# A change to a kernel

A Trainium2 kernel in raw Bass for eight cores. Each change is traced through the code before it is run; then its result is given, and at the end why.

## The inputs

From the reference program:

~~~python
kernel_name = 'mk_seq_postln_d1_jaxref_1024_e2a92d'
~~~

The reference program's inputs, by name, type and shape, before any split over the cores:

~~~text
L0_attn_x: float32 [1, 16384, 1024]
L0_attn_time_mix_k: float32 [1, 1, 1024]
L0_attn_time_mix_v: float32 [1, 1, 1024]
L0_attn_time_mix_r: float32 [1, 1, 1024]
L0_attn_time_decay: float32 [16, 64]
L0_attn_time_first: float32 [16, 64]
L0_attn_Wk: float32 [1024, 1024]
L0_attn_Wv: float32 [1024, 1024]
L0_attn_Wr: float32 [1024, 1024]
L0_attn_Wo: float32 [1024, 1024]
L0_attn_ln_g: float32 [1024]
L0_attn_ln_b: float32 [1024]
L0_ffn_gate_w: float32 [8, 1024]
L0_ffn_w_up: float32 [8, 2048, 1024]
L0_ffn_w_down: float32 [8, 1024, 2048]
L0_ffn_expert_bias: float32 [8]
~~~

## The kernel

This version passes the check below. Parts that the changes do not touch are left out, as marked.

~~~python
import contextlib
import numpy as np
import concourse.bass as bass
import concourse.mybir as mybir
from concourse.bass_utils import run_bass_kernel_spmd
F32 = mybir.dt.float32
BF16 = mybir.dt.bfloat16
I32 = mybir.dt.int32
U8 = mybir.dt.uint8
AF = mybir.ActivationFunctionType
ALU = mybir.AluOpType
AX = mybir.AxisListType
NCORES = 8
C = 1024
KC = 8
TC = 2048
WARM = 512
TT = 512
NT = 1 + TC // TT
NE = 8
HID = 2048
HC = HID // 128
LN_EPS = 1e-5
NEG = -1e30
NSUB = TC // 128
QE = 8192
NSLOT = 8
RING = 8
NRE = 4
NYB = 8
NPAIR = 23
SPLIT = 12
NBLK = 2 * NPAIR
ORDER = [u for i in range(SPLIT) for u in (i, NPAIR - 1 - i)][:NPAIR]
assert sorted(ORDER) == list(range(NPAIR))
FIRST = [2 * _n for _n in range(NPAIR + 1)]
NLIST = NPAIR
CST = {}
_n = 0
for _name, _w in (("tmk", 8), ("tmv", 8), ("tmr", 8), ("td", 8), ("tf", 8), ("g", 8), ("b", 8),
                  ("gate", 64), ("ident", 128), ("eb", 32), ("pri", 32), ("ebase", 32),
                  ("p", 1), ("sub", 16), ("iota", 128), ("k256", 64), ("lt", 72), ("eq", 8), ("j", 1), ("j1", 1),
                  ("iota1", NBLK), ("erow", 128), ("wrow", 16), ("e2k", 8)):
    CST[_name] = (_n, _n + _w)
    _n += _w
CSTW = _n
class Signal:
    def __init__(self, sem, known):
        self.sem = sem
        self.known = known
        self.found = {}
        self.n = 0
    def up(self, *event, step=1):
        self.n += step
        self.found[event] = self.n
        return self.sem, step
    def at(self, *event):
        return self.known[event] if self.known is not None else 1
def view(t, first, *dims, partitions=128):
    return bass.AP(t, first, [[t.shape[1], partitions], *[list(d) for d in dims]])
SIGNALS = ("p_k", "p_v", "p_r", "p_stat", "p_wo", "p_round", "p_logit", "p_rank", "p_setup", "p_count", "p_tok",
           "p_up", "p_dn", "p_xt",
           "a_dec", "a_k", "a_osq", "a_cvec", "a_setup", "a_sq", "a_root", "a_x1b", "a_x1", "a_gt", "a_score",
           "a_relu", "a_xt", "a_ss", "a_sd", "a_out",
           "v_tm", "v_mixk", "v_mixv", "v_mixr", "v_kv", "v_scan", "v_state", "v_wkv", "v_o",
           "v_gb", "v_wo", "v_st", "v_z", "v_ln", "v_mask", "v_pre", "v_dst", "v_hot", "v_tok", "v_tab", "v_fin", "v_h", "v_yb",
           "v_z1", "v_z2", "v_nm", "v_set",
           "g_d", "g_x")
LOADS = ("d_cst", "d_cstb", "d_wk", "d_wv", "d_wr", "d_wo", "d_x", "d_x1",
         "d_xr0", "d_xr1", "d_xr2", "d_xr3", "d_x1in", "d_out", "d_y")
def build_once(known):
    nc = bass.Bass("TRN2", target_bir_lowering=False)
    xt_d = nc.dram_tensor("xt", [NT, 128, KC * (TT + 1)], F32, kind="ExternalInput").ap()
    xr_d = nc.dram_tensor("xr", [TC, C], F32, kind="ExternalInput").ap()
    wk_d = nc.dram_tensor("wk", [128, KC * C], F32, kind="ExternalInput").ap()
    wv_d = nc.dram_tensor("wv", [128, KC * C], F32, kind="ExternalInput").ap()
    wr_d = nc.dram_tensor("wr", [128, KC * C], F32, kind="ExternalInput").ap()
    wo_d = nc.dram_tensor("wo", [128, KC * C], F32, kind="ExternalInput").ap()
    wx_d = nc.dram_tensor("wx", [NE * 16 * 128, QE // 4], F32, kind="ExternalInput").ap()
    cst_d = nc.dram_tensor("cst", [128, CSTW], F32, kind="ExternalInput").ap()
    cstb_d = nc.dram_tensor("cstb", [128, 384], F32, kind="ExternalInput").ap()
    out_d = nc.dram_tensor("out", [TC, C], F32, kind="ExternalOutput").ap()
    x1_d = nc.dram_tensor("x1", [TC, C], BF16, kind="Internal").ap()
    y_d = nc.dram_tensor("y", [NBLK * 128, C], BF16, kind="Internal").ap()
    st = contextlib.ExitStack()
    with st:
        def sb(name, shape, dt):
            return st.enter_context(nc.sbuf_tensor(name, shape, dt))
        W8 = sb("W8", [128, NSLOT * QE * 2], U8)
        XTN = KC * (TT + 1)
        F8 = sb("F8", [128, 4 * XTN + 6 * 8192 + 4096], U8)
        CONST = sb("CONST", [128, CSTW], F32)
        CONSTB = sb("CONSTB", [128, 384], BF16)
        DEC = sb("DEC", [128, KC], F32)
        STATE = sb("STATE", [128, KC], F32)
        SMALL = sb("SMALL", [128, 96], F32)
        MASK1 = sb("MASK1", [128, NSUB * NE], BF16)
        MASK2 = sb("MASK2", [128, NSUB * NE], BF16)
        PRE = sb("PRE", [128, 32], BF16)
        CUM = sb("CUM", [128, NE], BF16)
        BOTH = sb("BOTH", [128, 32], BF16)
        D1 = sb("D1", [128, NSUB], F32)
        D2 = sb("D2", [128, NSUB], F32)
        LOI = sb("LOI", [128, 16], I32)
        HILO = sb("HILO", [128, 16], F32)
        TOKS = sb("TOKS", [128, 256], F32)
        HIGH = sb("HIGH", [128, 8 * 128], BF16)
        PI1 = sb("PI1", [128, NSUB], I32)
        PI2 = sb("PI2", [128, NSUB], I32)
        WW1 = sb("WW1", [128, NSUB], F32)
        WW2 = sb("WW2", [128, NSUB], F32)
        RT = sb("RT", [128, 320], F32)
        EX = sb("EX", [128, 112], F32)
        TOK = sb("TOK", [128, 128], F32)
        ONEHOT = sb("ONEHOT", [128, NBLK], F32)
        IDX = sb("IDX", [128, NBLK], I32)
        GROUP = sb("GROUP", [128, 2 * NPAIR], F32)
        LASTS = sb("LASTS", [128, 6 * NSUB], F32)
        def c(name, a=0, b=None):
            lo, hi = CST[name]
            return CONST[:, lo + a:(hi if b is None else lo + b)]
        TRI = CONSTB[:, 0:128]
        ONEB = CONSTB[:, 128:256]
        IDB = CONSTB[:, 256:384]
        IDF = c("ident")
        SL = 2 * QE
        SLOT = [W8[:, i * SL:(i + 1) * SL].bitcast(BF16) for i in range(NSLOT)]
        WKT, WVT, WRT, WOT = [w.rearrange("p (k m) -> p k m", k=KC) for w in SLOT[0:4]]
        O = W8[:, 4 * SL:4 * SL + 8192].bitcast(BF16).rearrange("p (k t) -> p k t", k=KC)
        OSQ = W8[:, 4 * SL + 8192:5 * SL].bitcast(BF16).rearrange("p (k t) -> p k t", k=KC)
        GB = W8[:, 3 * SL + 8192:3 * SL + 12288].bitcast(F32).rearrange("p (k m) -> p k m", k=KC)
        SUMS = W8[:, 3 * SL + 12288:4 * SL].bitcast(F32)
        PICKG, PICKB, ONES = [W8[:, 3 * SL + 6144 + 512 * i:3 * SL + 6656 + 512 * i].bitcast(F32) for i in range(3)]
        ZX = W8[:, 5 * SL:6 * SL].bitcast(F32).rearrange("p (j c) -> p j c", j=4)
        X1B = W8[:, 6 * SL:6 * SL + 8192].bitcast(BF16).rearrange("p (n c) -> p n c", n=4)
        GT = W8[:, 6 * SL + 8192:6 * SL + 12288].bitcast(F32).rearrange("p (k t) -> p k t", k=KC)
        LOW = W8[:, 6 * SL + 12288:7 * SL].bitcast(BF16).rearrange("p (n r) -> p n r", n=8)
        WOS = W8[:, 5 * SL:7 * SL].bitcast(F32).rearrange("p (k m) -> p k m", k=KC)
        KB, KV, A, D = [[W8[:, 7 * SL + 4096 * n + 2048 * i:7 * SL + 4096 * n + 2048 * (i + 1)].bitcast(F32)
                         for i in range(2)] for n in range(4)]
        XT = F8[:, 0:4 * XTN].bitcast(F32).rearrange("p (k t) -> p k t", k=KC)
        MK, MV, MR = [[F8[:, 4 * XTN + (2 * i + b) * 8192:4 * XTN + (2 * i + b + 1) * 8192].bitcast(BF16)
                       .rearrange("p (k t) -> p k t", k=KC) for b in range(2)] for i in range(3)]
        CV = F8[:, 4 * XTN + 49152:4 * XTN + 53248].bitcast(F32)
        MEANW = CV
        XG = F8[:, 0:16384].bitcast(BF16).rearrange("p (n c) -> p n c", n=RING)
        XTT = [F8[:, 16384 + 4096 * i:20480 + 4096 * i].bitcast(BF16).rearrange("p (k t) -> p k t", k=KC)
               for i in range(2)]
        HT = [F8[:, 24576 + 8192 * i:32768 + 8192 * i].bitcast(BF16).rearrange("p (k t) -> p k t", k=HC)
              for i in range(2)]
        RE = [F8[:, 40960 + 1024 * i:41984 + 1024 * i].bitcast(BF16) for i in range(NRE)]
        YB = [F8[:, 45056 + 2048 * i:47104 + 2048 * i].bitcast(BF16) for i in range(NYB)]
        WIDX = F8[:, 61440:61440 + 64 * NPAIR].bitcast(I32)
        JUNK = F8[:, 40960:45056].bitcast(BF16)
        YA = W8[:, 4 * SL:8 * SL].bitcast(BF16).rearrange("p (n c) -> p n c", n=2 * NSUB)
        X1L = [F8[:, o:o + 2048].bitcast(BF16) for o in [2048 * i for i in range(12)] + [32768 + 2048 * i for i in range(4)]]
        OUT = W8[:, 0:4 * SL].bitcast(F32).rearrange("p (n c) -> p n c", n=NSUB)
        U = [st.enter_context(nc.psum_tensor(f"U{i}", [128, 1024], F32)) for i in range(4)]
        P = [U[i // 2][:, (i % 2) * 512:(i % 2) * 512 + 512] for i in range(8)]
        PB = [p.bitcast(BF16) for p in P]
        sg = {s: Signal(st.enter_context(nc.semaphore(s)), known and known[s]) for s in SIGNALS}
        sem = {s: st.enter_context(nc.semaphore(s)) for s in LOADS}
        wsem = [st.enter_context(nc.semaphore(f"w{i}")) for i in range(NSLOT)]
        gsem = [st.enter_context(nc.semaphore(f"rows{s}")) for s in range(RING)]
        ysem = [st.enter_context(nc.semaphore(f"y{i}")) for i in range(NYB)]
        tsem = [st.enter_context(nc.semaphore(f"ya{i}")) for i in range(NSUB)]
        xrsem = [sem["d_xr0"], sem["d_xr1"], sem["d_xr2"], sem["d_xr3"]]
        def up(name, *event):
            return sg[name].up(*event)
        def at(name, *event):
            return sg[name].sem, sg[name].at(*event)
        def down_bank(n, half, b):
            return 5 + (4 * n + 2 * half + b) % 3
        V, S, T_, G, SY = nc.vector, nc.scalar, nc.tensor, nc.gpsimd, nc.sync
        blk = st.enter_context(nc.Block())
        LAST = NT - 1
        @blk.tensor
        def _(eng):
            def project(bank, w, x, mc):
                for kc in range(KC):
                    ins = T_.matmul(P[bank], w[:, kc, mc * 128:(mc + 1) * 128], x[:, kc, :],
                                    start=(kc == 0), stop=(kc == KC - 1))
                return ins
            def gate_round(t, m, bank):
                j, half = divmod(m, 2)
                eng.wait_ge(*at("a_x1", t, j))
                for i in range(4):
                    k = half * 4 + i
                    ins = T_.transpose(P[bank][:, i * 128:(i + 1) * 128],
                                       ZX[:, j, k * 128:(k + 1) * 128], IDF)
                ins.then_inc(*up("p_round", t, m))
            def logits(t, j):
                eng.wait_ge(*at("a_gt", t, 2 * j + 1))
                if t > 1 and j == 0:
                    eng.wait_ge(*at("a_score", t - 1))
                    eng.wait_ge(*at("v_dst", t - 1, "d"))
                for k in range(KC):
                    ins = T_.matmul(P[7][:, j * 8:(j + 1) * 8], GT[:, k, :],
                                    c("gate", k * 8, k * 8 + 8),
                                    start=(k == 0), stop=(k == KC - 1))
                ins.then_inc(*up("p_logit", t, j))
            def rank(t):
                eng.wait_ge(*at("v_pre", t))
                eng.wait_ge(*at("a_score", t))
                T_.matmul(P[7][:, 64:96], TRI, BOTH[:, :], start=True, stop=False)
                T_.matmul(P[7][:, 64:96], ONEB, PRE[:, :], start=False, stop=True
                          ).then_inc(*up("p_rank", t))
            def tokens(t):
                eng.wait_ge(*at("v_hot", t, "s"))
                for i in range(8):
                    ins = T_.matmul(P[1][:, 0:256], HIGH[:, i * 128:(i + 1) * 128], LOW[:, i, :],
                                    start=(i == 0), stop=(i == 7))
                ins.then_inc(*up("p_tok", t))
            def fold(mc):
                if mc == 0:
                    eng.wait_ge(sem["d_wo"], 16)
                    eng.wait_ge(*at("v_gb"))
                if mc < 4:
                    for kc in (2 * mc, 2 * mc + 1):
                        for n in range(2):
                            ins = T_.matmul(P[6 + n], GB[:, kc, :], WOS[:, kc, n * 512:(n + 1) * 512],
                                            start=(kc == 0), stop=(kc == KC - 1))
                    if mc == 3:
                        ins.then_inc(*up("p_setup", "sums"))
                elif mc in (5, 6):
                    eng.wait_ge(*at("a_setup", "sums" if mc == 5 else "mean"))
                    for n in range(2):
                        ins = T_.matmul(P[6 + n], PICKG if mc == 5 else PICKB, SUMS[:, n * 512:(n + 1) * 512],
                                        start=True, stop=True)
                    ins.then_inc(*up("p_setup", "g" if mc == 5 else "b"))
            def attention(t):
                b = t % 2
                for mc in range(KC):
                    if mc == 0:
                        eng.wait_ge(sem["d_wk"], 16)
                        eng.wait_ge(*at("v_mixk", t, KC - 1))
                    if t > 3 and mc == 1:
                        eng.wait_ge(*at("v_tok", t - 3))
                    if mc >= 2:
                        eng.wait_ge(*at("a_k", t, mc - 2))
                    elif t > 0:
                        eng.wait_ge(*at("a_k", t - 1, KC - 2 + mc))
                    if t > 1 and mc == 0:
                        eng.wait_ge(*at("v_st", t - 1, "mean"))
                    project(mc % 2, WKT, MK[b], mc).then_inc(*up("p_k", t, mc))
                    if mc == 0:
                        eng.wait_ge(sem["d_wv"], 16)
                        eng.wait_ge(*at("v_mixv", t, KC - 1))
                    if mc >= 2:
                        eng.wait_ge(*at("v_kv", t, mc - 2))
                    elif t > 0:
                        eng.wait_ge(*at("v_kv", t - 1, KC - 2 + mc))
                    if t > 1 and mc == 0:
                        eng.wait_ge(*at("v_z", t - 1, 2))
                    project(2 + mc % 2, WVT, MV[b], mc).then_inc(*up("p_v", t, mc))
                    if t > 0:
                        if mc == 0:
                            eng.wait_ge(sem["d_wr"], 16)
                            eng.wait_ge(*at("v_mixr", t, KC - 1))
                        if mc >= 2:
                            eng.wait_ge(*at("v_o", t, mc - 2))
                        if t > 1 and mc == 0:
                            eng.wait_ge(*at("v_z", t - 1, 3))
                        project(4 + mc % 2, WRT, MR[b], mc).then_inc(*up("p_r", t, mc))
                    if t == 1:
                        fold(mc)
                    if t > 1:
                        if mc > 0:
                            eng.wait_ge(*at("a_gt", t - 1, mc - 1))
                        if mc in (2, 4, 6):
                            logits(t - 1, mc // 2 - 1)
                        gate_round(t - 1, mc, 6)
                    if t > 2 and mc == 1:
                        rank(t - 2)
            def stats(t):
                eng.wait_ge(*at("v_o", t, KC - 1))
                eng.wait_ge(*at("a_osq", t, KC - 1))
                if t == 1:
                    eng.wait_ge(sem["d_cstb"], 16)
                for j in range(4):
                    for i, src in enumerate((O, OSQ)):
                        for kc in range(KC):
                            ins = T_.matmul(P[0][:, 2 * j + i:2 * j + i + 1],
                                            src[:, kc, j * 128:(j + 1) * 128], ONEB[:, 0:1],
                                            start=(kc == 0), stop=(kc == KC - 1))
                ins.then_inc(*up("p_stat", t))
            def out_proj(t):
                if t == 1:
                    eng.wait_ge(*at("v_wo", KC - 1))
                for j in range(4):
                    if j >= 2:
                        eng.wait_ge(*at("v_z", t, j - 2))
                    for n in range(2):
                        for kc in range(KC):
                            ins = T_.matmul(P[2 + 2 * (j % 2) + n], O[:, kc, j * 128:(j + 1) * 128],
                                            WOT[:, kc, n * 512:(n + 1) * 512],
                                            start=(kc == 0), stop=(kc == KC - 1))
                    ins.then_inc(*up("p_wo", t, j))
            attention(0)
            for t in range(1, NT):
                attention(t)
                if t > 1:
                    logits(t - 1, 3)
                stats(t)
                if t > 2:
                    tokens(t - 2)
                out_proj(t)
            rank(LAST - 1)
            for m in range(8):
                bank = (0, 2, 6)[m % 3]
                if m >= 3:
                    eng.wait_ge(*at("a_gt", LAST, m - 3))
                elif bank == 2:
                    eng.wait_ge(*at("v_z", LAST, 2))
                elif bank == 0:
                    eng.wait_ge(*at("v_st", LAST, "mean"))
                gate_round(LAST, m, bank)
                if m in (3, 5, 7):
                    logits(LAST, m // 2 - 1)
# ... lines 320 to 332 left out
            def rows_t(blk):
                eng.wait_ge(gsem[blk % RING], 16 * (blk // RING + 1))
                if blk >= 1:
                    eng.wait_ge(*at("a_xt", blk - 1))
                for k in range(KC):
                    ins = T_.transpose(PB[4][:, k * 128:(k + 1) * 128],
                                       XG[:, blk % RING, k * 128:(k + 1) * 128], IDB)
                ins.then_inc(*up("p_xt", blk))
            def weights(n, quarter):
                q = 4 * (n % 2) + quarter
                eng.wait_ge(wsem[q], 16 + 64 * (n // 2))
                return SLOT[q]
            def up_half(n, half):
# ... lines 346 to 348 left out
                for j in range(4 * half, 4 * half + 4):
                    if j >= 4:
                        eng.wait_ge(*at("a_relu", n, j - 4))
                    elif n > 0:
                        eng.wait_ge(*at("a_relu", n - 1, HC // 2 - 4 + j))
                    for hb in (2 * j, 2 * j + 1):
# ... lines 355 to 359 left out
            def down_half(n, half):
                w = weights(n, 2 + half).rearrange("p (k m) -> p k m", k=HC)
                for b in range(2):
                    if 4 * n + 2 * half + b >= 3:
                        eng.wait_ge(*at("v_yb", 4 * n + 2 * half + b - 3))
                    for k in range(HC):
                        ins = T_.matmul(P[down_bank(n, half, b)], HT[n % 2][:, k, b * 128:(b + 1) * 128],
                                        w[:, k, :], start=(k == 0), stop=(k == HC - 1))
                    ins.then_inc(*up("p_dn", n, b, half))
# ... lines 369 to 383 left out
        def _(eng):
            def mix(t, kc, name, dst, tm):
                if kc == 0 and t >= 2:
                    eng.wait_ge(*at({"v_mixk": "p_k", "v_mixv": "p_v", "v_mixr": "p_r"}[name], t - 2, KC - 1)) \
                        if not (name == "v_mixr" and t == 2) else None
                eng.wait_ge(*at("g_d", t, kc))
                V.scalar_tensor_tensor(dst[t % 2][:, kc, :], D[kc % 2], c(tm, kc, kc + 1),
                                       XT[:, kc, 0:TT], ALU.mult, ALU.add
                                       ).then_inc(*up(name, t, kc))
            def mixes(t, kc, which):
                if "k" in which:
                    mix(t, kc, "v_mixk", MK, "tmk")
                if "v" in which:
                    mix(t, kc, "v_mixv", MV, "tmv")
                if "r" in which and t > 0:
                    mix(t, kc, "v_mixr", MR, "tmr")
            def chain(t, mc):
# ... lines 401 to 410 left out
                V.tensor_tensor_scan(A[i], view(DEC, mc, [0, TT]), KV[i],
                                     STATE[:, mc:mc + 1] if t > 0 else 0.0, ALU.mult, ALU.add
                                     ).then_inc(*up("v_scan", t, mc))
                if nxt:
# ... lines 415 to 423 left out
                if t > 0:
                    if t > 1 and mc == 0:
                        eng.wait_ge(*at("p_wo", t - 1, 3))
                    eng.wait_ge(*at("v_wkv", t, mc))
# ... lines 428 to 430 left out
            def fold():
                eng.wait_ge(*at("a_setup", "mean"))
                eng.wait_ge(*at("p_setup", "b"))
                for kc in range(KC):
                    V.scalar_tensor_tensor(WOT[:, kc, :], WOS[:, kc, :], c("g", kc, kc + 1), MEANW,
                                           ALU.mult, ALU.subtract).then_inc(*up("v_wo", kc))
# ... lines 437 to 450 left out
            def zed(t, j):
                eng.wait_ge(*at("p_wo", t, j))
                eng.wait_ge(*at("g_x", t, j))
                V.scalar_tensor_tensor(ZX[:, j, :], U[1 + j % 2][:, :], RSTD0[:, j:j + 1], ZX[:, j, :],
                                       ALU.mult, ALU.add, accum_out=SMALL[:, 32 + j:33 + j]
                                       ).then_inc(*up("v_z", t, j))
            def norm1(t, j):
                s_, ss, mean, var, std, rstd, nmr, sq = [SMALL[:, 32 + 4 * i + j:33 + 4 * i + j]
                                                         for i in range(8)]
                eng.wait_ge(*at("v_z", t, j))
                V.tensor_scalar(mean, s_, 1.0 / C, None, ALU.mult).then_inc(*up("v_ln", t, j, "m"))
                eng.wait_ge(*at("a_sq", t, j))
                eng.wait_ge(*at("v_ln", t, j, "m"))
                V.tensor_tensor(sq, mean, mean, ALU.mult).then_inc(*up("v_ln", t, j, "sq"))
                V.tensor_scalar(var, ss, 1.0 / C, LN_EPS, ALU.mult, ALU.add
                                ).then_inc(*up("v_ln", t, j, "e"))
                eng.wait_ge(*at("v_ln", t, j, "e"))
                V.tensor_tensor(var, var, sq, ALU.subtract).then_inc(*up("v_ln", t, j, "v"))
            def norm1b(t, j):
                s_, ss, mean, var, std, rstd, nmr, sq = [SMALL[:, 32 + 4 * i + j:33 + 4 * i + j]
                                                         for i in range(8)]
                eng.wait_ge(*at("a_root", t, j))
                V.reciprocal(rstd, std).then_inc(*up("v_ln", t, j, "r"))
                eng.wait_ge(*at("v_ln", t, j, "r"))
                V.scalar_tensor_tensor(nmr, mean, -1.0, rstd, ALU.mult, ALU.mult
                                       ).then_inc(*up("v_ln", t, j, "n"))
            SC = RT[:, 0:32]
            BI, EQ, PR, B2, DD, TM, TN = [RT[:, 32 * i:32 * i + 32] for i in range(1, 8)]
            M1, F1 = RT[:, 256:260], RT[:, 260:264]
            def by_e(a):
                return a.rearrange("p (j e) -> p j e", j=4)
            def spread(a, first, n=NE, j=4):
                return view(a, first, [1, j], [0, n])
# ... lines 484 to 496 left out
            def masks(t):
# ... lines 498 to 512 left out
                for j in range(1, 5):
                    dst = PRE[:, 8 * j:8 * j + 8] if j < 4 else CUM[:, :]
                    ins = V.tensor_tensor(dst, PRE[:, 8 * j - 8:8 * j], BOTH[:, 8 * j - 8:8 * j],
                                          ALU.add)
                    if j < 4:
                        ins.then_inc(*up("v_mask", t, "p", j))
                        eng.wait_ge(*at("v_mask", t, "p", j))
                    else:
                        ins.then_inc(*up("v_pre", t))
                for i, (m, ww) in enumerate(((MASK1, WW1), (MASK2, WW2))):
# ... lines 523 to 527 left out
            def places(t):
# ... lines 529 to 543 left out
                V.tensor_scalar(LOI[:, 8:16], LOI[:, 0:8], 127, None, ALU.bitwise_and
                                ).then_inc(*up("v_dst", t, "and"))
                eng.wait_ge(*at("v_dst", t, "and"))
                V.tensor_copy(HILO[:, 0:8], LOI[:, 8:16]).then_inc(*up("v_dst", t, "lo"))
                eng.wait_ge(*at("v_dst", t, "lo"))
# ... lines 549 to 564 left out
                for i in range(2):
                    V.tensor_tensor(LOW[:, 4 * i:4 * i + 4, 128:256], LOW[:, 4 * i:4 * i + 4, 128:256],
                                    view(CONST, CST["sub"][0] + 4 * t - 4, [1, 4], [0, 128]), ALU.mult
                                    ).then_inc(*up("v_hot", t, "s") if i else up("v_hot", t, "s0"))
            def add_tokens(t):
                eng.wait_ge(*at("p_tok", t))
                if t == 1:
                    V.tensor_copy(TOKS[:, :], P[1][:, 0:256]).then_inc(*up("v_tok", t))
                else:
                    eng.wait_ge(*at("v_tok", t - 1))
                    V.tensor_tensor(TOKS[:, :], TOKS[:, :], P[1][:, 0:256], ALU.add
                                    ).then_inc(*up("v_tok", t))
# ... lines 577 to 579 left out
            eng.wait_ge(*at("v_set", 1))
            eng.wait_ge(sem["d_cst"], 16)
            for kc in range(KC):
                V.tensor_scalar(GB[:, kc, 0:64], ONES[:, 0:64], c("g", kc, kc + 1), None, ALU.mult
# ... lines 584 to 594 left out
            for t in range(1, NT):
                for mc in range(KC):
                    chain(t, mc)
                    if t == 1 and mc == 6:
                        fold()
                    if mc == 1 and t > 2:
                        places(t - 2)
                norm0(t)
# ... lines 603 to 622 left out
            ROWS, PAIRS, BEFORE, BASE, SEL = 0, 8, 17, 25, 33
            def ex(first, n=8):
                return EX[:, first:first + n]
# ... lines 626 to 648 left out
            AT, LEFT, PLACE = [ex(SEL + 2 + i, 1) for i in range(3)]
# ... lines 650 to 666 left out
            def pairs(first, a, b):
                return GROUP[:, first + a:first + b]
            FROM, SKIP, N = 0, NPAIR, NPAIR - 1
# ... lines 670 to 688 left out
            def tables():
                V.scalar_tensor_tensor(ex(BASE), ex(BEFORE), 256.0, c("e2k"), ALU.mult, ALU.subtract
                                       ).then_inc(*up("v_fin", "base"))
                eng.wait_ge(*at("v_fin", "base"))
            def positions(a, m, d, pi):
                V.tensor_tensor(P8, view(m, 0, [8, NSUB], [1, 8]), view(EX, BASE, [0, NSUB], [1, 8]), ALU.mult
                                ).then_inc(*up("v_fin", a, "x"))
                eng.wait_ge(*at("v_fin", a, "x"))
                V.tensor_reduce(RT[:, 128:128 + NSUB], P8, AX.X, ALU.add).then_inc(*up("v_fin", a, "base"))
                eng.wait_ge(*at("v_fin", a, "base"))
                V.tensor_tensor(pi[:, :], RT[:, 128:128 + NSUB], d[:, :], ALU.add
                                ).then_inc(*up("v_fin", a, "pos"))
                eng.wait_ge(*at("v_fin", a, "pos"))
            def squares(n):
                for j in range(HC // 2):
                    eng.wait_ge(*at("a_relu", n, j))
                    if n > 1 and j == 0:
                        eng.wait_ge(*at("p_dn", n - 2, 1, 1))
                    V.tensor_tensor(HT[n % 2][:, 2 * j:2 * j + 2, :].rearrange("p k t -> p (k t)"),
                                    RE[j % NRE], RE[j % NRE], ALU.mult).then_inc(*up("v_h", n, j))
            def rows_out(n, half, b):
                blk = FIRST[n] + b
                eng.wait_ge(*at("p_dn", n, b, half))
                if half == 0 and blk >= NYB:
                    eng.wait_ge(ysem[blk % NYB], 16 * (blk // NYB))
                V.tensor_copy(YB[blk % NYB][:, 512 * half:512 * half + 512], P[down_bank(n, half, b)]
                              ).then_inc(*up("v_yb", 4 * n + 2 * half + b))
# ... lines 716 to 732 left out
            eng.wait_ge(*at("v_fin", "w2", 1))
            eng.wait_ge(sem["d_x1in"], 32)
            def col(k, i):
                return LASTS[:, k * NSUB + i:k * NSUB + i + 1]
            def sum_a(i):
                eng.wait_ge(tsem[i], 32)
                V.scalar_tensor_tensor(OUT[:, i, :], YA[:, 2 * i, :], WW1[:, i:i + 1], X1L[i],
                                       ALU.mult, ALU.add).then_inc(*up("v_z1", i))
            def sum_b(i):
                eng.wait_ge(*at("v_z1", i))
                V.scalar_tensor_tensor(OUT[:, i, :], YA[:, 2 * i + 1, :], WW2[:, i:i + 1], OUT[:, i, :],
                                       ALU.mult, ALU.add, accum_out=col(0, i)
                                       ).then_inc(*up("v_z2", i))
# ... lines 746 to 758 left out
            def scales(i):
                eng.wait_ge(*at("a_sd", i))
                V.reciprocal(col(5, i), col(4, i)).then_inc(*up("v_nm", i, "r"))
                eng.wait_ge(*at("v_nm", i, "r"))
                V.scalar_tensor_tensor(col(3, i), col(2, i), -1.0, col(5, i), ALU.mult, ALU.mult
                                       ).then_inc(*up("v_nm", i, "n"))
# ... lines 765 to 774 left out
        def _(eng):
            STD = SMALL[:, 12:16]
            VAR = SMALL[:, 8:12]
            def k_copy(t, mc):
                eng.wait_ge(*at("p_k", t, mc))
                if mc >= 2:
                    eng.wait_ge(*at("v_kv", t, mc - 2))
                elif t > 0:
                    eng.wait_ge(*at("v_kv", t - 1, KC - 2 + mc))
                S.activation(KB[mc % 2], P[mc % 2], AF.Copy).then_inc(*up("a_k", t, mc))
            def o_square(t, mc):
                eng.wait_ge(*at("v_o", t, mc))
                if t > 1 and mc == 0:
                    eng.wait_ge(*at("p_stat", t - 1))
                S.activation(OSQ[:, mc, :], O[:, mc, :], AF.Square).then_inc(*up("a_osq", t, mc))
            def gate_copy(t, m, bank):
                half = m % 2
                eng.wait_ge(*at("p_round", t, m))
                if m >= 2:
                    eng.wait_ge(*at("p_logit", t, m // 2 - 1))
                elif t > 1:
                    eng.wait_ge(*at("p_logit", t - 1, 3))
                S.activation(GT[:, 4 * half:4 * half + 4, :].rearrange("p k t -> p (k t)"), P[bank],
                             AF.Copy).then_inc(*up("a_gt", t, m))
            def score(t):
                eng.wait_ge(*at("p_logit", t, 3))
                if t > 1:
                    eng.wait_ge(*at("v_mask", t - 1, "ww", 1))
                S.activation(RT[:, 0:32], U[3][:, 512:544], AF.Sigmoid).then_inc(*up("a_score", t))
            def small(k, j):
                return SMALL[:, 32 + 4 * k + j:33 + 4 * k + j]
            def square(t, j):
                eng.wait_ge(*at("v_z", t, j))
                if t > 1:
                    eng.wait_ge(sem["d_x1"], 16 * 4 * (t - 1))
                S.activation(X1B[:, j, :], ZX[:, j, :], AF.Square, accum_out=small(1, j)
                             ).then_inc(*up("a_sq", t, j))
                eng.wait_ge(*at("v_ln", t, j, "v"))
                S.activation(small(4, j), small(3, j), AF.Sqrt).then_inc(*up("a_root", t, j))
            def normal(t, j):
                eng.wait_ge(*at("v_ln", t, j, "n"))
                eng.wait_ge(*at("a_sq", t, j))
                S.activation(X1B[:, j, :], ZX[:, j, :], AF.Identity, bias=small(6, j), scale=small(5, j)
                             ).then_inc(*up("a_x1b", t, j))
                S.activation(ZX[:, j, :], ZX[:, j, :], AF.Identity, bias=small(6, j), scale=small(5, j)
                             ).then_inc(*up("a_x1", t, j))
            eng.wait_ge(sem["d_cst"], 16)
            S.activation(DEC[:, :], c("td"), AF.Exp).then_inc(*up("a_dec"))
            for mc in range(KC):
                k_copy(0, mc)
            for t in range(1, NT):
                for mc in range(KC):
                    k_copy(t, mc)
                    if t > 1 and mc > 0:
                        gate_copy(t - 1, mc - 1, 6)
                    if t == 1 and mc == 4:
                        eng.wait_ge(*at("p_setup", "sums"))
                        S.activation(SUMS, U[3][:, :], AF.Copy).then_inc(*up("a_setup", "sums"))
                    if t == 1 and mc == 5:
                        eng.wait_ge(*at("p_setup", "g"))
                        S.activation(MEANW, U[3][:, :], AF.Copy).then_inc(*up("a_setup", "mean"))
                    if mc > 0:
                        o_square(t, mc - 1)
                if t > 1:
                    gate_copy(t - 1, 7, 6)
                o_square(t, KC - 1)
                if t == 1:
                    eng.wait_ge(*at("p_setup", "b"))
                    eng.wait_ge(*at("v_wo", KC - 1))
                    S.activation(CV, U[3][:, :], AF.Copy).then_inc(*up("a_cvec"))
                if t > 1:
                    score(t - 1)
                eng.wait_ge(*at("v_st", t, "var"))
                S.activation(STD, VAR, AF.Sqrt).then_inc(*up("a_root", t, "o"))
                square(t, 0)
                square(t, 1)
                normal(t, 0)
                square(t, 2)
                normal(t, 1)
                square(t, 3)
                normal(t, 2)
                normal(t, 3)
            for m in range(8):
                gate_copy(LAST, m, (0, 2, 6)[m % 3])
                if m == 4:
                    S.activation(SMALL[:, 80:81], SMALL[:, 32:33], AF.Sigmoid)
            score(LAST)
            def relu(n, j):
                eng.wait_ge(*at("p_up", n, j))
                if j >= NRE:
                    eng.wait_ge(*at("v_h", n, j - NRE))
                elif n > 0:
                    eng.wait_ge(*at("v_h", n - 1, HC // 2 - NRE + j))
                S.activation(RE[j % NRE], P[j % 4], AF.Relu).then_inc(*up("a_relu", n, j))
            def rows_t(n, b):
                blk = FIRST[n] + b
                eng.wait_ge(*at("p_xt", blk))
                if n >= 2 and b == 0:
                    eng.wait_ge(*at("p_up", n - 2, HC // 2 - 1))
                S.activation(XTT[n % 2][:, :, b * 128:(b + 1) * 128],
                             PB[4].rearrange("p (k t) -> p k t", k=KC), AF.Copy
                             ).then_inc(*up("a_xt", blk))
            for b in range(2):
                rows_t(0, b)
            for n in range(NLIST):
                for j in range(HC // 2):
                    relu(n, j)
                if n + 1 < NLIST:
                    for b in range(2):
                        rows_t(n + 1, b)
            def col(k, i):
                return LASTS[:, k * NSUB + i:k * NSUB + i + 1]
            for i in range(NSUB + 1):
                if i < NSUB:
                    eng.wait_ge(*at("v_z2", i))
                    S.activation(JUNK[:, 1024 * (i % 2):1024 * (i % 2) + 1024], OUT[:, i, :], AF.Square,
                                 accum_out=col(1, i)).then_inc(*up("a_ss", i))
                    eng.wait_ge(*at("v_nm", i, "v"))
                    S.activation(col(4, i), col(1, i), AF.Sqrt).then_inc(*up("a_sd", i))
                if i > 0:
                    eng.wait_ge(*at("v_nm", i - 1, "n"))
                    S.activation(OUT[:, i - 1, :], OUT[:, i - 1, :], AF.Identity, bias=col(3, i - 1),
                                 scale=col(5, i - 1)).then_inc(*up("a_out", i - 1))
        @blk.gpsimd
        def _(eng):
            def delta(t, kc):
                if kc == 0:
                    eng.wait_ge(sem["d_x"], 16 * (t + 1))
                if kc >= 2:
                    eng.wait_ge(*at("v_mixk" if t == 0 else "v_mixr", t, kc - 2))
                    if t == 0:
                        eng.wait_ge(*at("v_mixv", t, kc - 2))
                elif t > 0:
                    eng.wait_ge(*at("v_mixv" if t == 1 else "v_mixr", t - 1, KC - 2 + kc))
                G.tensor_tensor(D[kc % 2], XT[:, kc, 1:TT + 1], XT[:, kc, 0:TT], ALU.subtract
                                ).then_inc(*up("g_d", t, kc))
            def residual(t, j):
                eng.wait_ge(xrsem[j], 16 * t)
                if t == 1 and j == 0:
                    eng.wait_ge(*at("a_cvec"))
                G.tensor_tensor(ZX[:, j, :], ZX[:, j, :], CV, ALU.add).then_inc(*up("g_x", t, j))
            def preload(which, quarter):
                q, row = 4 * which + quarter, 2048 * (7 * which) + 512 * quarter
                G.dma_start(SLOT[q].rearrange("p (k c) -> p k c", k=4),
                            wx_d[row:row + 512, :].rearrange("(k p) c -> p k c", p=128)
                            ).then_inc(wsem[q], 16)
            def load(n, quarter):
                q = 4 * (n % 2) + quarter
                eng.wait_ge(*at(*(("p_up", n - 2, 3), ("p_up", n - 2, 7), ("p_dn", n - 2, 1, 0),
                       ("p_dn", n - 2, 1, 1))[quarter]))
                for k in range(4):
                    col = 16 * ORDER[n] + 4 * quarter + k
                    G.indirect_dma_start(SLOT[q][:, k * 2048:(k + 1) * 2048], None, wx_d,
                                         bass.IndirectOffsetOnAxis(WIDX[:, col:col + 1], 0),
                                         bounds_check=LAST_ROW, oob_is_err=False
                                         ).then_inc(wsem[q], 16)
            def gather(n):
                for b in range(2):
                    blk = FIRST[n] + b
                    if blk >= RING:
                        eng.wait_ge(*at("p_xt", blk - RING))
                    col = 2 * ORDER[n] + b
                    G.indirect_dma_start(XG[:, blk % RING, :], None, x1_d,
                                         bass.IndirectOffsetOnAxis(IDX[:, col:col + 1], 0)
                                         ).then_inc(gsem[blk % RING], 16)
            LAST_ROW = G.to_reg(NE * 16 * 128 - 1)
            G.dma_start(CONSTB[:, :], cstb_d).then_inc(sem["d_cstb"], 16)
            G.dma_start(WKT, wk_d.rearrange("p (k m) -> p k m", k=KC)).then_inc(sem["d_wk"], 16)
            G.dma_start(WVT, wv_d.rearrange("p (k m) -> p k m", k=KC)).then_inc(sem["d_wv"], 16)
            for kc in range(KC):
                delta(0, kc)
            G.dma_start(WRT, wr_d.rearrange("p (k m) -> p k m", k=KC)).then_inc(sem["d_wr"], 16)
            for kc in range(KC):
                delta(1, kc)
            for t in range(1, NT):
                for kc in range(KC):
                    if t + 1 < NT:
                        delta(t + 1, kc)
                for j in range(4):
                    residual(t, j)
            eng.wait_ge(*at("p_r", LAST, KC - 1))
            for quarter in range(3):
                preload(0, quarter)
            eng.wait_ge(*at("p_wo", LAST, 3))
            preload(0, 3)
            preload(1, 0)
            eng.wait_ge(*at("v_tab", "idx"))
            eng.wait_ge(sem["d_x1"], 16 * 16)
            for n in range(2):
                gather(n)
            eng.wait_ge(*at("p_round", LAST, 7))
            preload(1, 1)
            eng.wait_ge(*at("p_tok", LAST))
            preload(1, 2)
            eng.wait_ge(*at("v_o", LAST, KC - 1))
            preload(1, 3)
            for n in range(2, 4):
                gather(n)
            eng.wait_ge(*at("v_tab", "widx"))
            for quarter in range(2):
                load(2, quarter)
            for n in range(3, NLIST + 1):
                if n < NLIST:
                    load(n, 0)
                    load(n, 1)
                if n + 1 < NLIST:
                    gather(n + 1)
                load(n - 1, 2)
                load(n - 1, 3)
            eng.wait_ge(*at("p_xt", NBLK - 1))
            eng.wait_ge(*at("p_up", NLIST - 1, HC // 2 - 1))
            G.dma_start(F8[:, 0:24576].bitcast(BF16).rearrange("p (n c) -> p n c", n=12),
                        x1_d[0:1536, :].rearrange("(n p) c -> p n c", p=128)).then_inc(sem["d_x1in"], 16)
            eng.wait_ge(*at("p_dn", NLIST - 2, 1, 1))
            G.dma_start(F8[:, 32768:40960].bitcast(BF16).rearrange("p (n c) -> p n c", n=4),
                        x1_d[1536:2048, :].rearrange("(n p) c -> p n c", p=128)).then_inc(sem["d_x1in"], 16)
            eng.wait_ge(*at("p_dn", NLIST - 1, 1, 1))
            eng.wait_ge(*at("v_fin", "b", "pos"))
            for i in range(NYB):
                eng.wait_ge(ysem[i], 16 * len(range(i, NBLK, NYB)))
            for i in range(NSUB):
                for k, pi in enumerate((PI1, PI2)):
                    G.indirect_dma_start(YA[:, 2 * i + k, :], None, y_d,
                                         bass.IndirectOffsetOnAxis(pi[:, i:i + 1], 0)
                                         ).then_inc(tsem[i], 16)
            for i in range(NSUB):
                eng.wait_ge(tsem[i], 32)
        @blk.sync
        def _(eng):
            def x_load(t):
                SY.dma_start(XT, xt_d[t].rearrange("p (k t) -> p k t", k=KC)).then_inc(sem["d_x"], 16)
            SY.dma_start(CONST[:, :], cst_d).then_inc(sem["d_cst"], 16)
            x_load(0)
            eng.wait_ge(*at("v_mixk", 0, KC - 1))
            eng.wait_ge(*at("v_mixv", 0, KC - 1))
            x_load(1)
            SY.dma_start(WOS, wo_d.rearrange("p (k m) -> p k m", k=KC)).then_inc(sem["d_wo"], 16)
            eng.wait_ge(*at("v_mixk", 1, KC - 1))
            eng.wait_ge(*at("v_mixv", 1, KC - 1))
            eng.wait_ge(*at("v_mixr", 1, KC - 1))
            x_load(2)
            for t in range(1, NT):
                for j in range(4):
                    if t == 1:
                        eng.wait_ge(*at("v_wo", KC - 1))
                    else:
                        eng.wait_ge(*at("p_round", t - 1, 2 * j + 1))
                    r = (t - 1) * TT + j * 128
                    SY.dma_start(ZX[:, j, :], xr_d[r:r + 128, :]).then_inc(xrsem[j], 16)
                if t + 2 < NT:
                    eng.wait_ge(*at("v_mixr", t + 1, KC - 1))
                    x_load(t + 2)
                for j in range(4):
                    eng.wait_ge(*at("a_x1b", t, j))
                    r = (t - 1) * TT + j * 128
                    SY.dma_start(x1_d[r:r + 128, :], X1B[:, j, :]
                                 ).then_inc(sem["d_x1"], 16)
            for n in range(NLIST):
                for b in range(2):
                    blk, place = FIRST[n] + b, 2 * ORDER[n] + b
                    eng.wait_ge(*at("v_yb", 4 * n + 2 + b))
                    SY.dma_start(y_d[place * 128:(place + 1) * 128, :], YB[blk % NYB]
                                 ).then_inc(ysem[blk % NYB], 16)
            for i in range(NSUB):
                eng.wait_ge(*at("a_out", i))
                SY.dma_start(out_d[i * 128:(i + 1) * 128, :], OUT[:, i, :]).then_inc(sem["d_out"], 16)
            eng.wait_ge(sem["d_out"], 16 * NSUB)
            for i in range(NYB):
                eng.wait_ge(ysem[i], 16 * len(range(i, NBLK, NYB)))
    return nc, {s: sg[s].found for s in SIGNALS}
def build_nc():
    _, counts = build_once(None)
    nc, again = build_once(counts)
    assert counts == again
    return nc
_NC_CACHE = {}
def _get_nc():
    if "nc" not in _NC_CACHE:
        _NC_CACHE["nc"] = build_nc()
    return _NC_CACHE["nc"]
def kernel(L0_attn_x, L0_attn_time_mix_k, L0_attn_time_mix_v, L0_attn_time_mix_r,
           L0_attn_time_decay, L0_attn_time_first, L0_attn_Wk, L0_attn_Wv,
           L0_attn_Wr, L0_attn_Wo, L0_attn_ln_g, L0_attn_ln_b, L0_ffn_gate_w,
           L0_ffn_w_up, L0_ffn_w_down, L0_ffn_expert_bias):
    x = np.asarray(L0_attn_x, dtype=np.float32).reshape(NCORES * TC, C)
    def put(name, value):
        lo, hi = CST[name]
        cst[:, lo:hi] = value
    def vec(v):
        return np.asarray(v, np.float32).reshape(KC, 128).T
    cst = np.zeros((128, CSTW), np.float32)
    put("tmk", vec(L0_attn_time_mix_k))
    put("tmv", vec(L0_attn_time_mix_v))
    put("tmr", vec(L0_attn_time_mix_r))
    put("td", vec(L0_attn_time_decay))
    put("tf", vec(L0_attn_time_first))
    put("g", vec(L0_attn_ln_g))
    put("b", vec(L0_attn_ln_b))
    gate = np.asarray(L0_ffn_gate_w, np.float32)
    put("gate", gate.T.reshape(KC, 128, NE).transpose(1, 0, 2).reshape(128, KC * NE))
    put("ident", np.eye(128, dtype=np.float32))
    put("eb", np.tile(np.asarray(L0_ffn_expert_bias, np.float32).reshape(1, NE), (1, 4)))
    put("pri", np.tile(NE - np.arange(NE), 4)[None, :])
    put("ebase", np.tile(TC * np.arange(NE), 4)[None, :])
    put("p", np.arange(128)[:, None])
    put("sub", np.arange(NSUB)[None, :])
    put("iota", np.arange(128)[None, :])
    over = np.tile(256 * np.arange(8), (NE, 1))
# ... lines 1083 to 1085 left out
    for e in range(NE):
        if e < NE // 2:
            lt[e, 0:e] = 1
        else:
            lt[e, e:NE] = -1
            lt[e, NE] = 1
    put("lt", lt.reshape(1, -1))
    put("eq", np.repeat(np.eye(NE), 16, axis=0))
    put("j", np.tile(np.arange(16), NE)[:, None])
    put("j1", 1 + np.tile(np.arange(16), NE)[:, None])
# ... lines 1096 to 1101 left out
    def chunks(w):
        r, n = w.shape
        return np.ascontiguousarray(w.reshape(r // 128, 128, n).transpose(1, 0, 2).reshape(128, -1))
    def square(w):
        return chunks(np.asarray(w, np.float32).T)
# ... lines 1107 to 1134 left out
~~~

## The check

Each version is built for the chip and then run in the instruction-level simulator with its race detector on. The run must end, and the outputs must be finite and agree with the reference within bounds. A version can fail by a data race, a semaphore race, a deadlock, NaN or inf, wrong values, a read of memory that it has not written, or a refusal by the build. The simulator fills memory that was never written with NaN and refuses most reads of bytes that still belong to an earlier tile.

## Change 1, to the kernel above

~~~diff
--- before.py
+++ after.py
@@ -66,7 +66,7 @@
            "v_gb", "v_wo", "v_st", "v_z", "v_ln", "v_mask", "v_pre", "v_dst", "v_hot", "v_tok", "v_tab", "v_fin", "v_h", "v_yb",
            "v_z1", "v_z2", "v_nm", "v_set",
            "g_d", "g_x")
-LOADS = ("d_cst", "d_cstb", "d_wk", "d_wv", "d_wr", "d_wo", "d_x", "d_x1",
+LOADS = ("d_cst", "d_cstb", "d_x_half", "d_wk_half", "d_wv_half", "d_wk", "d_wv", "d_wr", "d_wo", "d_x", "d_x1",
          "d_xr0", "d_xr1", "d_xr2", "d_xr3", "d_x1in", "d_out", "d_y")
 def build_once(known):
     nc = bass.Bass("TRN2", target_bir_lowering=False)
@@ -231,6 +231,8 @@
             def attention(t):
                 b = t % 2
                 for mc in range(KC):
+                    if t == 0 and mc == KC // 2:
+                        eng.wait_ge(sem["d_wk_half"], 16)
                     if mc == 0:
                         eng.wait_ge(sem["d_wk"], 16)
                         eng.wait_ge(*at("v_mixk", t, KC - 1))
@@ -243,6 +245,8 @@
                     if t > 1 and mc == 0:
                         eng.wait_ge(*at("v_st", t - 1, "mean"))
                     project(mc % 2, WKT, MK[b], mc).then_inc(*up("p_k", t, mc))
+                    if t == 0 and mc == KC // 2:
+                        eng.wait_ge(sem["d_wv_half"], 16)
                     if mc == 0:
                         eng.wait_ge(sem["d_wv"], 16)
                         eng.wait_ge(*at("v_mixv", t, KC - 1))
@@ -900,6 +904,8 @@
             def delta(t, kc):
                 if kc == 0:
                     eng.wait_ge(sem["d_x"], 16 * (t + 1))
+                if t == 0 and kc == KC // 2:
+                    eng.wait_ge(sem["d_x_half"], 16)
                 if kc >= 2:
                     eng.wait_ge(*at("v_mixk" if t == 0 else "v_mixr", t, kc - 2))
                     if t == 0:
@@ -939,8 +945,12 @@
                                          ).then_inc(gsem[blk % RING], 16)
             LAST_ROW = G.to_reg(NE * 16 * 128 - 1)
             G.dma_start(CONSTB[:, :], cstb_d).then_inc(sem["d_cstb"], 16)
-            G.dma_start(WKT, wk_d.rearrange("p (k m) -> p k m", k=KC)).then_inc(sem["d_wk"], 16)
-            G.dma_start(WVT, wv_d.rearrange("p (k m) -> p k m", k=KC)).then_inc(sem["d_wv"], 16)
+            for m, s in ((0, "d_wk"), (C // 2, "d_wk_half")):
+                G.dma_start(WKT[:, :, m:m + C // 2],
+                            wk_d.rearrange("p (k m) -> p k m", k=KC)[:, :, m:m + C // 2]).then_inc(sem[s], 16)
+            for m, s in ((0, "d_wv"), (C // 2, "d_wv_half")):
+                G.dma_start(WVT[:, :, m:m + C // 2],
+                            wv_d.rearrange("p (k m) -> p k m", k=KC)[:, :, m:m + C // 2]).then_inc(sem[s], 16)
             for kc in range(KC):
                 delta(0, kc)
             G.dma_start(WRT, wr_d.rearrange("p (k m) -> p k m", k=KC)).then_inc(sem["d_wr"], 16)
@@ -1004,7 +1014,10 @@
             def x_load(t):
                 SY.dma_start(XT, xt_d[t].rearrange("p (k t) -> p k t", k=KC)).then_inc(sem["d_x"], 16)
             SY.dma_start(CONST[:, :], cst_d).then_inc(sem["d_cst"], 16)
-            x_load(0)
+            for k, s in ((0, "d_x"), (KC // 2, "d_x_half")):
+                SY.dma_start(XT[:, k:k + KC // 2, :],
+                             xt_d[0].rearrange("p (k t) -> p k t", k=KC)[:, k:k + KC // 2, :]
+                             ).then_inc(sem[s], 16)
             eng.wait_ge(*at("v_mixk", 0, KC - 1))
             eng.wait_ge(*at("v_mixv", 0, KC - 1))
             x_load(1)
~~~

### Trace

**Step 1. The hunks in order.**
- `LOADS` gains `d_x_half`, `d_wk_half`, `d_wv_half`, which is three more semaphores.
- `attention` gains a TensorE wait on `d_wk_half` at `t == 0 and mc == 4`, and one on `d_wv_half` between the K and V projections of that `mc`.
- `delta` gains a GpSimd wait on `d_x_half` at t=0, kc=4.
- The load of `WKT` becomes two DMAs by output columns m: 0:512 on `d_wk`, 512:1024 on `d_wk_half`. `WVT` is handled alike.
- `x_load(0)` becomes two SP DMAs by k: rows 0:4 of `XT` on `d_x`, rows 4:8 on `d_x_half`.
- No buffer, PSUM bank or shape of a compute operand changes.

**Step 2. Do the semaphores exist, and do they fit?**
`sem = {s: st.enter_context(nc.semaphore(s)) for s in LOADS}` makes every listed name. `SIGNALS` has 14 p, 16 a, 27 v and 2 g names, so 59. `LOADS` goes from 15 to 18. `wsem`, `gsem` and `ysem` have 8 each and `tsem` has 16, which makes 40. The total is 117. The Trainium skill's overview gives the 256 on the core, of which some are reserved, and there is room. `xrsem` picks by name, so inserting names does not shift it.

**Step 3. Which columns of `WKT` does each projection read?**
`project` reads `w[:, kc, mc * 128:(mc + 1) * 128]` for all eight kc.
- mc=0 reads columns 0:128 and mc=3 reads 384:512. Both lie in the half signalled by `d_wk`, awaited at mc=0.
- mc=4 reads 512:640. The new wait on `d_wk_half` stands at the top of that trip, ahead of `project(mc % 2, WKT, MK[b], mc)`.
- mc=7 reads 896:1024 and follows the same wait on the same engine.

Had the split been by kc, mc=0 would have needed both halves, since it contracts over all kc. The slice is on the last dimension, `WKT[:, :, m:m + C // 2]`, so the split matches the reads. For t≥1 the TensorE stream has already passed both waits.

**Step 4. The same for `WVT`.**
The wait for `d_wv_half` follows the K projection of mc=4 and precedes `project(2 + mc % 2, WVT, MV[b], mc)`. The V projections at mc=0..3 read columns below 512, under `d_wv`. No other printed line reads `WVT` earlier. The two halves together write 8·1024 bf16 elements per partition, so no column stays unwritten.

**Step 5. Are the weight DMAs legal, and is the source matched?**
The source is fp32 and the destination bf16, so the DMA casts. The Trainium skill's DMA page ties a cast to the GpSimd queue, and `G.dma_start` keeps it there. Destination and source are both [128, 8, 512] with the same m range, and partitions stay in dim 0. Runs are 512 elements: 1024 runs over 128 partitions, 64 per engine if all 16 take part. The last dimension is contiguous. The destination starts at byte 1024 within a k row, which is aligned to 2 bytes.

**Step 6. Can a matmul of the first half race with the DMA of the second?**
Matmuls mc=0..3 do not wait for `d_wk_half`. For k=0 the first half is bytes 0:1024 of the slot and the second 1024:2048; for k=1 they are 2048:3072 and 3072:4096. The ranges interleave but share no byte. The two writing DMAs are disjoint in the same way, so their completion order is immaterial. Each has its own semaphore, so a partial count of one cannot fill the other's 16.

**Step 7. Which rows of `XT` does the first window read, and under which wait?**
`delta(0, kc)` reads `XT[:, kc, 1:TT + 1]` and `XT[:, kc, 0:TT]`, row kc only.
- kc=0 waits for `d_x` ≥ 16, which rows 0:4 now give.
- kc=3 reads row 3, in the first half.
- kc=4 waits for `d_x_half` ≥ 16 before its subtraction, and kc=7 follows.

Column TT lies inside its own row of 513, so no read at kc=3 spills into row 4.

**Step 8. Vector also reads `XT`. Does it have an order behind the second half?**
`mix` reads `XT[:, kc, 0:TT]` but first does `eng.wait_ge(*at("g_d", t, kc))`. The increment of `g_d` for (0,4) comes from an instruction behind the `d_x_half` wait on GpSimd, so rows 4 to 7 are ordered for Vector by that chain. `chain` and the Vector top are partly left out; the printed readers of `XT` are these two.

**Step 9. Does the `d_x` count still fit later windows?**
At t=0 `d_x` reaches 16 by the first half alone. `x_load(1)` adds 16, and `delta(1, 0)` waits for 32; `x_load(2)` gives 48 for t=2. Could `x_load(1)` bring `d_x` up while the first half is unfinished? Its issue waits for `v_mixk` and `v_mixv` of (0,7), which follow `g_d` (0,7), itself behind both waits. So `d_x` stands at 16 before the next increment is issued.

**Step 10. Can `x_load(1)` overwrite rows still being loaded or read?**
The same chain covers `d_x_half`: SP passes `v_mixk` (0,7) and `v_mixv` (0,7) only after GpSimd saw the second half complete. Deltas and mixes of rows 0..7 have run by then. Write after write and write after read are both ordered.

**Step 11. Could a new wait block for ever?**
SP issues the constants and both `XT` halves with no wait between them. GpSimd issues the four weight DMAs before `delta(0, 0)`, and none depends on a delta. TensorE at mc=4 waits for a DMA issued unconditionally. `delta(0, 4)` then waits on `v_mixk` and `v_mixv` (0,2), which need `g_d` (0,2) and, ahead of the mixes on Vector, `d_cst`. No cycle closes.

**Step 12. Later reuse of the slots.**
`preload(0, 0)` and `preload(0, 1)` overwrite SLOT 0 and 1 after `p_r` (LAST, 7). That TensorE increment comes after all K and V projections on the in-order engine, hence after both half waits. So the new DMAs are also complete before that overwrite.

**Step 13. Weighing.**
No fault was found. The riskiest new access is the mc=4 read of `WKT` columns 512:640, closed by `eng.wait_ge(sem["d_wk_half"], 16)`; next is Vector's read of `XT` row 4, closed through `g_d`. What remains is the left-out part of Vector and how finely the race detector compares the interleaved halves. The forecast is a pass.

Verdict before the run: it passes the check (chance of passing: 93 in 100).

### Result

The version passed the check. It also gave the right result on a Trainium2 chip.

## Why change 1 passed

A near version failed with a semaphore race:

~~~text
SemaphoreRace: Pool (I-10738) waits for semaphore $165 d_x >= 16, which can be met by SP (I-11526) (incremented it to 16) and also by SP (I-11527) (incremented it to 32): on hardware the wait may pass after either.
~~~

From that version to this one (the hunks that bear on the fault; 3 others are left out):

~~~diff
--- before.py
+++ after.py
@@ -67,5 +67,5 @@
            "v_z1", "v_z2", "v_nm", "v_set",
            "g_d", "g_x")
-LOADS = ("d_cst", "d_cstb", "d_wk", "d_wv", "d_wr", "d_wo", "d_x", "d_x1",
+LOADS = ("d_cst", "d_cstb", "d_x_half", "d_wk_half", "d_wv_half", "d_wk", "d_wv", "d_wr", "d_wo", "d_x", "d_x1",
          "d_xr0", "d_xr1", "d_xr2", "d_xr3", "d_x1in", "d_out", "d_y")
 def build_once(known):
@@ -901,8 +903,8 @@
         def _(eng):
             def delta(t, kc):
-                if t == 0 and kc in (0, KC // 2):
-                    eng.wait_ge(sem["d_x"], 16 if kc == 0 else 32)
-                elif kc == 0:
-                    eng.wait_ge(sem["d_x"], 16 * (t + 2))
+                if kc == 0:
+                    eng.wait_ge(sem["d_x"], 16 * (t + 1))
+                if t == 0 and kc == KC // 2:
+                    eng.wait_ge(sem["d_x_half"], 16)
                 if kc >= 2:
                     eng.wait_ge(*at("v_mixk" if t == 0 else "v_mixr", t, kc - 2))
@@ -1013,8 +1015,8 @@
                 SY.dma_start(XT, xt_d[t].rearrange("p (k t) -> p k t", k=KC)).then_inc(sem["d_x"], 16)
             SY.dma_start(CONST[:, :], cst_d).then_inc(sem["d_cst"], 16)
-            for k in (0, KC // 2):
+            for k, s in ((0, "d_x"), (KC // 2, "d_x_half")):
                 SY.dma_start(XT[:, k:k + KC // 2, :],
                              xt_d[0].rearrange("p (k t) -> p k t", k=KC)[:, k:k + KC // 2, :]
-                             ).then_inc(sem["d_x"], 16)
+                             ).then_inc(sem[s], 16)
             eng.wait_ge(*at("v_mixk", 0, KC - 1))
             eng.wait_ge(*at("v_mixv", 0, KC - 1))
~~~

The place most easily broken is GpSimd's first read of `XT`. SP issues both halves of window 0 with no wait between them, so both are in flight together. The wait `eng.wait_ge(sem["d_x"], 16 * (t + 1))` must mean that rows 0:4 have landed. It does, because the second half counts on its own name, `for k, s in ((0, "d_x"), (KC // 2, "d_x_half"))`, and rows 4 to 7 stand behind `eng.wait_ge(sem["d_x_half"], 16)`. Vector's `mix` reads the same rows only after `g_d`.

The near version put both halves on `sem["d_x"]` and waited for 16 at kc=0 and 32 at kc=4. The message names that first wait: `d_x >= 16` can be met by SP (I-11526) and also by SP (I-11527). The rule comes from the message, and the Trainium skill's DMA page agrees: with two DMAs in flight on one semaphore, the engine completions of the later one can fill the count of the earlier.

Later counts on `d_x` stay sound. `x_load(1)` is issued only after `v_mixk` and `v_mixv` of (0, 7), which follow `g_d` (0, 7) and so both half waits. `d_x` is then at 16, and the only increment in flight towards 32 is that of `x_load(1)`.

The trace in hindsight. The forecast was right. Steps 7 and 9 decided it: each half of `XT` is awaited under its own semaphore before its rows are read, and `d_x` stands at 16 before `x_load(1)` is issued. Step 6 states the governing principle, for the weights: a partial count of one DMA cannot fill the other's 16. The count of 117 semaphores recounts as 59 + 18 + 40. Step 8 leaned partly on the left-out part of `chain` and Vector's top. The pass settles step 13's doubt about how finely the detector compares the interleaved halves, for this run.

To carry over. When one DMA is split into two that are in flight together, check that a wait for the first part counts on a semaphore which the second part does not increment, and that each later increment of that semaphore is ordered after the earlier wait or after the increments which that wait counts.
